# A change to a kernel

A Trainium2 kernel in raw Bass. Each change is traced through the code before it is run; then its result is given, and at the end why.

## The inputs

From the reference program:

~~~python
kernel_name = 'mk_cond_resid_d2_seqx_r2_609f6d'
_drawn_inputs = setup_inputs
def setup_inputs(seed: int=0):
    np.random.seed(seed)
    _w = jnp.asarray
    def _rec_inputs():
        import jax
        import jax.numpy as jnp
        _rk = jax.random.key(seed)
        x = -0.000125 + 0.9999 * jax.random.normal(jax.random.fold_in(_rk, 1), (2, 2048, 512), jnp.float32)
        _lenS = 2048 - jax.random.randint(jax.random.fold_in(_rk, 7), (2,), 0, max(1, 2048 // 4) + 1, jnp.int32)
        _lenS2 = 2048 - jax.random.randint(jax.random.fold_in(_rk, 8), (2,), 0, max(1, 2048 // 4) + 1, jnp.int32)
        cond_1024 = -0.00493535 + 1.00056 * jax.random.normal(jax.random.fold_in(_rk, 11), (2, 512), jnp.float32)
        return (x, cond_1024)
    x, cond_1024 = _rec_inputs()
    def _L0_cond_setup():
        import jax, jax.numpy as jnp
        import numpy as np
        N, T, D, H = (64, 256, 512, 512)
        key = jax.random.key(seed)
        k1, k2, k3, k4 = jax.random.split(key, 4)
        x = jax.random.normal(k1, (N, T, D), dtype=jnp.float32)
        h0 = jax.random.normal(k2, (N, H), dtype=jnp.float32)
        Wx = jax.random.normal(k3, (D, H), dtype=jnp.float32) / np.sqrt(D)
        Wh = jax.random.normal(k4, (H, H), dtype=jnp.float32) / np.sqrt(H)
        b = jnp.zeros((H,), dtype=jnp.float32)
        return {'x': x, 'h0': h0, 'Wx': Wx, 'Wh': Wh, 'b': b}
    _L0_cond_all = _L0_cond_setup()
    _L0_cond_in = {k: v for k, v in _L0_cond_all.items() if k in ('Wx', 'Wh', 'b')}
    del _L0_cond_all
    def _L1_cond_setup():
        import jax, jax.numpy as jnp
        import numpy as np
        N, T, D, H = (64, 256, 512, 512)
        key = jax.random.key(seed)
        k1, k2, k3, k4 = jax.random.split(key, 4)
        x = jax.random.normal(k1, (N, T, D), dtype=jnp.float32)
        h0 = jax.random.normal(k2, (N, H), dtype=jnp.float32)
        Wx = jax.random.normal(k3, (D, H), dtype=jnp.float32) / np.sqrt(D)
        Wh = jax.random.normal(k4, (H, H), dtype=jnp.float32) / np.sqrt(H)
        b = jnp.zeros((H,), dtype=jnp.float32)
        return {'x': x, 'h0': h0, 'Wx': Wx, 'Wh': Wh, 'b': b}
    _L1_cond_all = _L1_cond_setup()
    _L1_cond_in = {k: v for k, v in _L1_cond_all.items() if k in ('Wx', 'Wh', 'b')}
    del _L1_cond_all
    return {'x': x, 'cond_1024': cond_1024, 'L0_cond_Wx': _L0_cond_in['Wx'], 'L0_cond_Wh': _L0_cond_in['Wh'], 'L0_cond_b': _L0_cond_in['b'], 'L1_cond_Wx': _L1_cond_in['Wx'], 'L1_cond_Wh': _L1_cond_in['Wh'], 'L1_cond_b': _L1_cond_in['b']}
def setup_inputs(seed=0):
    import zlib
    import numpy as np
    out = dict(_drawn_inputs(seed))
    spreads = {'L0_cond_b': (0.0, 0.1), 'L1_cond_b': (0.0, 0.1)}
    factors = {'cond_1024': 3.199}
    for name, (base, spread) in spreads.items():
        noise = np.random.default_rng([zlib.crc32(name.encode()), seed]).standard_normal(out[name].shape)
        drawn = base * np.exp(spread * noise) if base else spread * noise
        out[name] = jnp.asarray(drawn.astype(out[name].dtype))
    for name, factor in factors.items():
        out[name] = (out[name] * factor).astype(out[name].dtype)
    return out
~~~

## The kernel

This version passes the check below.

~~~python
import concourse.bass as bass
from concourse import mybir
from contextlib import ExitStack
def residual_rnn_pair(nc, x_t, cond_t, wx0, wh0, b0, wx1, wh1, b1, out_t):
    fp32 = mybir.dt.float32
    fp16 = mybir.dt.float16
    ALU = mybir.AluOpType
    ACT = mybir.ActivationFunctionType
    AX = mybir.AxisListType
    P = 128
    D = wx0.shape[0]
    M = D // P
    B = cond_t.shape[1] // M
    U = 16
    CW = M * U * B
    C = x_t.shape[1] // CW
    S = 2
    HI, LO = 0, 1
    NW = 32
    H = 2
    V = 8
    PARTS = (slice(0, 12), slice(12, U))
    BANK = 512
    GROUP = U * S * B
    MH = M // H
    L = (0, 1)
    WSCALE = 4096.0
    BPARTS = 3
    STORES = [32, 32, 32, 16, 8, 4, 2, 1, 1]
    assert sum(STORES) == C
    B_STEPS = 3 * BPARTS - 1
    W_BLOCKS = [(kind, k) for kind in ("x", "h") for k in range(M)]
    assert len(W_BLOCKS) + BPARTS < U
    wx, wh, bias = (wx0, wx1), (wh0, wh1), (b0, b1)
    with ExitStack() as ctx:
        def sb(name, shape, dt):
            return ctx.enter_context(nc.sbuf_tensor(name, shape, dt))
        def sem(name):
            return ctx.enter_context(nc.semaphore(name))
        def per_layer(make, name, *args):
            return [make(f"{name}{l}", *args) for l in L]
        X = sb("X", [P, C * CW], fp32)
        cond = sb("cond", [P, M * B], fp32)
        w_f32 = {(kind, l): sb(f"w_f32_{kind}{l}", [P, M, D], fp32) for l in L for kind in ("x", "h")}
        w_part = {(kind, l): sb(f"w_part_{kind}{l}", [P, M, S, D], fp16) for l in L for kind in ("x", "h")}
        b_f32 = per_layer(sb, "b_f32_", [P, P], fp32)
        b_rest = per_layer(sb, "b_rest_", [P, P], fp32)
        b_tmp = per_layer(sb, "b_tmp_", [P, P], fp16)
        b_part = per_layer(sb, "b_part_", [P, P], fp16)
        b_select = sb("b_select", [P, M, U, B], fp16)
        x_part = per_layer(sb, "x_part_", [P, M, U, S, B], fp16)
        h_wide = per_layer(sb, "h_wide_", [P, M, NW], fp16)
        h_part = [h[:, :, 0:S * B].rearrange("p m (s b) -> p m s b", s=S) for h in h_wide]
        h_chunk = per_layer(sb, "h_chunk_", [P, M, U, B], fp32)
        z_sum = per_layer(sb, "z_sum_", [P, M, B], fp32)
        banks = ctx.enter_context(nc.psum_tensor("banks", [P, (H + 1) * len(L) * BANK], fp32))
        def z_bank(l, h):
            return (l * (H + 1) + H * h) * BANK
        def xw_bank(l):
            return (l * (H + 1) + 1) * BANK
        def xw_at(l, m):
            return xw_bank(l) + m * GROUP
        def z_terms(l, h, u):
            first, second = sorted((z_bank(l, h), xw_at(l, h * MH) + u * S * B))
            return bass.AP(banks, first, [[(H + 1) * len(L) * BANK, P], [GROUP, MH], [1, B],
                                         [second - first, 2], [B, S]])
        cond_loaded = sem("cond_loaded")
        x_first_loaded = sem("x_first_loaded")
        x_rest_loaded = sem("x_rest_loaded")
        b_loaded = per_layer(sem, "b_loaded_")
        wx_loaded = [[sem(f"wx_loaded_{l}_{h}") for h in range(H)] for l in L]
        wh_loaded = [[sem(f"wh_loaded_{l}_{h}") for h in range(H)] for l in L]
        zeroed = sem("zeroed")
        select_step = sem("select_step")
        wx_hi = per_layer(sem, "wx_hi_")
        wh_hi = per_layer(sem, "wh_hi_")
        wx_ready = per_layer(sem, "wx_ready_")
        wh_ready = per_layer(sem, "wh_ready_")
        b_step = sem("b_step")
        h0_hi = sem("h0_hi")
        x_hi = per_layer(sem, "x_hi_")
        x_ready = per_layer(sem, "x_ready_")
        proj_done = per_layer(sem, "proj_done_")
        z_ready = [[sem(f"z_ready_{l}_{h}") for h in range(H)] for l in L]
        sum_ready = [[sem(f"sum_ready_{l}_{h}") for h in range(H)] for l in L]
        tanh_done = [[sem(f"tanh_done_{l}_{h}") for h in range(H)] for l in L]
        h_ready = [[sem(f"h_ready_{l}_{h}") for h in range(H)] for l in L]
        h_used = [[sem(f"h_used_{l}_{part}") for part in range(len(PARTS))] for l in L]
        pool_waited = sem("pool_waited")
        stored = sem("stored")
        def half(h):
            return slice(h * MH, (h + 1) * MH)
        def steps_done(turn, u):
            return turn * U + (u + 1)
        def chunks_done(c):
            return (c + 1) * U
        def used(l, c, part):
            return (c + 1 + l) * U + (PARTS[part].start + 1)
        block = ctx.enter_context(nc.Block())
        FIRST = 2 * CW
        @block.sync
        def _(sp):
            def load_weights(kind, l, w, loaded):
                for h in range(H):
                    sp.dma_start(w_f32[kind, l][:, half(h), :],
                                 w[l].rearrange("(k p) n -> p k n", p=P)[:, half(h), :]).then_inc(loaded[l][h], 16)
            def load_bias(l):
                for part in range(BPARTS):
                    sp.dma_start(b_f32[l][32 * part:32 * part + M, :],
                                 bias[l].rearrange("(m p) -> m p", p=P)).then_inc(b_loaded[l], 16)
            load_weights("x", 0, wx, wx_loaded)
            sp.dma_start(X[:, 0:FIRST], x_t[:, 0:FIRST]).then_inc(x_first_loaded, 16)
            sp.wait_ge(zeroed, 1)
            load_bias(0)
            sp.dma_start(cond[:, :], cond_t).then_inc(cond_loaded, 16)
            load_weights("h", 0, wh, wh_loaded)
            load_bias(1)
            load_weights("x", 1, wx, wx_loaded)
            load_weights("h", 1, wh, wh_loaded)
            sp.dma_start(X[:, FIRST:], x_t[:, FIRST:]).then_inc(x_rest_loaded, 16)
            c = 0
            for n in STORES:
                sp.wait_ge(h_used[1][-1], used(1, c + n - 1, len(PARTS) - 1))
                sp.dma_start(out_t[:, c * CW:(c + n) * CW], X[:, c * CW:(c + n) * CW]).then_inc(stored, 16)
                c += n
            sp.wait_ge(stored, 16 * len(STORES))
        @block.gpsimd
        def _(pool):
            nc.gpsimd.memset(b_select[:, :, :, :], 0.0).then_inc(select_step, 1)
            for part in range(BPARTS):
                pool.wait_ge(select_step, part + 1)
                nc.gpsimd.affine_select(out=b_select[:, :, :, :], in_=b_select[:, :, :, :], compare_op=ALU.not_equal,
                                        fill=WSCALE, base=-32 * part, pattern=[[-1, M], [0, U], [0, B]],
                                        channel_multiplier=1).then_inc(select_step, 1)
            def chunk(c):
                return X[:, bass.ds(c * CW, CW)].rearrange("p (m u b) -> p m u b", m=M, u=U)
            def wait_apart(what, value):
                pool.wait_ge(what, value)
                pool.sem_inc(pool_waited, 1)
            def split_x0(c):
                nc.gpsimd.tensor_copy(x_part[0][:, :, :, HI, :], chunk(c)).then_inc(x_hi[0], 1)
                wait_apart(x_hi[0], c + 1)
                nc.gpsimd.tensor_tensor(x_part[0][:, :, :, LO, :], chunk(c), x_part[0][:, :, :, HI, :],
                                        ALU.subtract).then_inc(x_ready[0], U)
            def add_states(l, c, part):
                now = PARTS[part]
                nc.gpsimd.tensor_tensor(chunk(c)[:, :, now, :], chunk(c)[:, :, now, :], h_chunk[l][:, :, now, :],
                                        ALU.add).then_inc(h_used[l][part], U)
            def split_x1(c, part):
                now = PARTS[part]
                wait_apart(tanh_done[0][-1], steps_done(c, now.stop - 1))
                nc.gpsimd.tensor_tensor(x_part[1][:, :, now, HI, :], chunk(c)[:, :, now, :], h_chunk[0][:, :, now, :],
                                        ALU.add).then_inc(x_hi[1], 1)
                add_states(0, c, part)
                wait_apart(h_used[0][part], used(0, c, part))
                wait_apart(x_hi[1], c * len(PARTS) + part + 1)
                nc.gpsimd.tensor_tensor(x_part[1][:, :, now, LO, :], chunk(c)[:, :, now, :], x_part[1][:, :, now, HI, :],
                                        ALU.subtract).then_inc(x_ready[1], now.stop - now.start)
            def turn(c, split0=True, layer0=True, layer1=True):
                if split0:
                    wait_apart(proj_done[0], c + 1)
                    split_x0(c + 1)
                if layer0:
                    if not isinstance(c, int) or c >= 1:
                        wait_apart(proj_done[1], c)
                    for part in range(len(PARTS)):
                        split_x1(c, part)
                if layer1:
                    for part, now in enumerate(PARTS):
                        wait_apart(tanh_done[1][-1], steps_done(c, now.stop - 1))
                        add_states(1, c - 1, part)
            for l in L:
                for part in range(len(PARTS)):
                    pool.sem_inc(h_used[l][part], used(l, -1, part))
            for h in range(H):
                pool.sem_inc(z_ready[1][h], U)
                pool.sem_inc(sum_ready[1][h], U)
                pool.sem_inc(tanh_done[1][h], U)
            pool.wait_ge(x_first_loaded, 16)
            split_x0(0)
            pool.wait_ge(cond_loaded, 16)
            pool.wait_ge(zeroed, 1)
            start = cond[:, :].rearrange("p (m b) -> p m b", m=M)
            for l in L:
                nc.gpsimd.tensor_copy(h_part[l][:, :, HI, :], start).then_inc(h0_hi, 1)
            for l in L:
                pool.wait_ge(h0_hi, l + 1)
                for h in range(H):
                    nc.gpsimd.tensor_tensor(h_part[l][:, half(h), LO, :], start[:, half(h), :],
                                            h_part[l][:, half(h), HI, :], ALU.subtract).then_inc(h_ready[l][h], l * U + 1)
            turn(0, layer1=False)
            pool.wait_ge(x_rest_loaded, 16)
            with pool.Fori(1, C - 1) as c:
                turn(c)
            turn(C - 1, split0=False)
            pool.sem_inc(x_ready[0], U)
            turn(C, split0=False, layer0=False)
        @block.scalar
        def _(act):
            def convert_weights(l, kind, k):
                loaded, done = (wx_loaded, wx_hi) if kind == "x" else (wh_loaded, wh_hi)
                if k % MH == 0:
                    act.wait_ge(loaded[l][k // MH], 16)
                nc.scalar.activation(w_part[kind, l][:, k, HI, :], w_f32[kind, l][:, k, :], ACT.Copy,
                                     scale=WSCALE).then_inc(done[l], 1)
            for kind, k in W_BLOCKS:
                convert_weights(0, kind, k)
            def step(l, turn, u):
                for part, now in enumerate(PARTS):
                    if u == now.start:
                        act.wait_ge(h_used[l][part], steps_done(turn, u))
                for h in range(H):
                    act.wait_ge(sum_ready[l][h], steps_done(turn, u))
                    nc.scalar.activation(h_part[l][:, half(h), HI, :], z_sum[l][:, half(h), :], ACT.Tanh,
                                         scale=1.0 / WSCALE)
                    nc.scalar.activation(h_chunk[l][:, half(h), u, :], z_sum[l][:, half(h), :], ACT.Tanh,
                                         scale=1.0 / WSCALE).then_inc(tanh_done[l][h], 1)
            for u in range(U):
                step(0, 0, u)
                if u < len(W_BLOCKS):
                    convert_weights(1, *W_BLOCKS[u])
            with act.Fori(1, C) as c:
                for u in range(U):
                    step(0, c, u)
                    step(1, c, u)
            for u in range(U):
                step(1, C, u)
        @block.vector
        def _(dve):
            for l in L:
                nc.vector.memset(b_f32[l][:, :], 0.0)
                nc.vector.memset(b_part[l][:, :], 0.0)
                last = nc.vector.memset(h_wide[l][:, :, :], 0.0)
            last.then_inc(zeroed, 1)
            def split_bias(l, part):
                step = l * B_STEPS + 3 * part
                if part == 0:
                    dve.wait_ge(b_loaded[l], 16 * BPARTS)
                rest = b_rest[l] if part else b_f32[l]
                if part:
                    dve.wait_ge(b_step, step)
                nc.vector.tensor_copy(b_tmp[l][:, :], rest[:, :]).then_inc(b_step, 1)
                dve.wait_ge(b_step, step + 1)
                rows = slice(32 * part, 32 * part + M)
                nc.vector.tensor_copy(b_part[l][rows, :], b_tmp[l][rows, :]).then_inc(b_step, 1)
                if part < BPARTS - 1:
                    nc.vector.tensor_tensor(b_rest[l][:, :], rest[:, :], b_tmp[l][:, :],
                                            ALU.subtract).then_inc(b_step, 1)
            def split_weights(l, kind, k):
                hi, done = (wx_hi, wx_ready) if kind == "x" else (wh_hi, wh_ready)
                dve.wait_ge(hi[l], k + 1)
                nc.vector.scalar_tensor_tensor(
                    out=w_part[kind, l][:, k, LO, :], in0=w_f32[kind, l][:, k, :], scalar=WSCALE,
                    in1=w_part[kind, l][:, k, HI, :], op0=ALU.mult, op1=ALU.subtract).then_inc(done[l], 1)
            for kind, k in W_BLOCKS[:M]:
                split_weights(0, kind, k)
            for part in range(BPARTS):
                split_bias(0, part)
            for kind, k in W_BLOCKS[M:]:
                split_weights(0, kind, k)
            def split_layer1(u):
                if 1 <= u <= len(W_BLOCKS):
                    split_weights(1, *W_BLOCKS[u - 1])
                if 0 < u - len(W_BLOCKS) <= BPARTS:
                    split_bias(1, u - len(W_BLOCKS) - 1)
            registers = [dve.alloc_register(f"due_{n}") for n in range(2)]
            def count(turn, u):
                if isinstance(turn, int):
                    return steps_done(turn, u)
                dve.reg_mov(registers[u % 2], steps_done(turn, u))
                return dve.snap(registers[u % 2])
            def steps(layers, turn, behind=None):
                due = count(turn, 0)
                for u in range(U):
                    now = due
                    for l in layers:
                        for h in range(H):
                            dve.wait_ge(z_ready[l][h], now)
                            nc.vector.tensor_reduce(z_sum[l][:, half(h), :], z_terms(l, h, u), AX.XY,
                                                    ALU.add).then_inc(sum_ready[l][h], 1)
                        if l == layers[-1] and u + 1 < U:
                            due = count(turn, u + 1)
                        for h in range(H):
                            dve.wait_ge(tanh_done[l][h], now)
                            nc.vector.tensor_tensor(h_part[l][:, half(h), LO, :], h_chunk[l][:, half(h), u, :],
                                                    h_part[l][:, half(h), HI, :],
                                                    ALU.subtract).then_inc(h_ready[l][h], 1)
                    if behind:
                        behind(u)
            steps((0,), 0, behind=split_layer1)
            with dve.Fori(1, C) as c:
                steps(L, c)
            steps((1,), C)
        @block.tensor
        def _(pe):
            def project(l):
                into = banks[:, xw_bank(l):xw_bank(l) + M * GROUP]
                last = nc.tensor.matmul(into.rearrange("p (m u s b) -> p m u s b", m=M, u=U, s=S)[:, :, :, HI, :],
                                        b_part[l][:, :], b_select[:, :, :, :],
                                        start=True, stop=False, skip_group_check=True)
                for m in range(M):
                    for k in range(M):
                        for w in range(S):
                            last = nc.tensor.matmul(
                                banks[:, xw_at(l, m):xw_at(l, m) + GROUP],
                                w_part["x", l][:, k, w, m * P:(m + 1) * P],
                                x_part[l][:, k, :, :, :].rearrange("p u s b -> p (u s b)"),
                                start=False, stop=(m, k, w) == (M - 1, M - 1, S - 1), skip_group_check=True)
                last.then_inc(proj_done[l], 1)
            def step(l, n):
                for hk in range(H):
                    pe.wait_ge(h_ready[l][hk], n + 1)
                    for h in range(H):
                        for m in range(MH):
                            at = z_bank(l, h) + m * GROUP
                            for k in range(hk * MH, (hk + 1) * MH):
                                for w in range(S):
                                    last = nc.tensor.matmul(
                                        banks[:, at:at + NW],
                                        w_part["h", l][:, k, w, (h * MH + m) * P:(h * MH + m + 1) * P],
                                        h_wide[l][:, k, :], start=(hk, m, k, w) == (0, 0, 0, 0),
                                        stop=(hk, m, k, w) == (H - 1, MH - 1, M - 1, S - 1), skip_group_check=True)
                        if hk == H - 1:
                            last.then_inc(z_ready[l][h], 1)
            pe.wait_ge(select_step, 1 + BPARTS)
            pe.wait_ge(b_step, B_STEPS)
            pe.wait_ge(wx_ready[0], M)
            pe.wait_ge(x_ready[0], chunks_done(0))
            project(0)
            pe.wait_ge(wh_ready[0], M)
            for t in range(U):
                step(0, t)
            pe.wait_ge(x_ready[0], chunks_done(1))
            pe.wait_ge(sum_ready[0][-1], U)
            project(0)
            pe.wait_ge(b_step, 2 * B_STEPS)
            pe.wait_ge(wx_ready[1], M)
            pe.wait_ge(wh_ready[1], M)
            end = pe.alloc_register("end")
            with nc.Fori(1, C, engines=(mybir.EngineType.PE,)) as c:
                begin = pe.snap(c * U)
                pe.wait_ge(x_ready[1], chunks_done(c - 1))
                pe.wait_ge(sum_ready[1][-1], begin)
                project(1)
                pe.reg_mov(end, begin + U)
                with nc.Fori(begin, end, V, engines=(mybir.EngineType.PE,)) as n:
                    for v in range(V):
                        step(0, n + v)
                        step(1, n + v)
                pe.wait_ge(x_ready[0], chunks_done(c + 1))
                pe.wait_ge(sum_ready[0][-1], begin + U)
                project(0)
            pe.wait_ge(x_ready[1], chunks_done(C - 1))
            pe.wait_ge(sum_ready[1][-1], C * U)
            project(1)
            for u in range(U):
                step(1, C * U + u)
def kernel(x, cond_1024, L0_cond_Wx, L0_cond_Wh, L0_cond_b, L1_cond_Wx, L1_cond_Wh, L1_cond_b):
    import numpy as np
    import concourse.bacc as bacc
    from concourse.bass_utils import run_bass_kernel_spmd
    P, U = 128, 16
    x, cond = np.asarray(x), np.asarray(cond_1024)
    B, T, D = x.shape
    M, C = D // P, T // U
    x_t = x.reshape(B, C, U, M, P).transpose(4, 1, 3, 2, 0).reshape(P, -1)
    cond_t = cond.reshape(B, M, P).transpose(2, 1, 0).reshape(P, -1)
    arrays = {"x_t": x_t, "cond_t": cond_t, "wx0": L0_cond_Wx, "wh0": L0_cond_Wh, "b0": L0_cond_b,
              "wx1": L1_cond_Wx, "wh1": L1_cond_Wh, "b1": L1_cond_b}
    arrays = {name: np.ascontiguousarray(a) for name, a in arrays.items()}
    nc = bacc.Bacc("TRN2", target_bir_lowering=False, num_devices=1)
    ins = [nc.dram_tensor(name, a.shape, mybir.dt.from_np(a.dtype), kind="ExternalInput").ap()
           for name, a in arrays.items()]
    out_t = nc.dram_tensor("out_t", x_t.shape, mybir.dt.float32, kind="ExternalOutput").ap()
    residual_rnn_pair(nc, *ins, out_t)
    r = run_bass_kernel_spmd(nc, [arrays], core_ids=[0])
    got = r.results[0]["out_t"]
    return np.ascontiguousarray(got.reshape(P, C, M, U, B).transpose(4, 1, 3, 2, 0).reshape(B, T, D))
~~~

## The check

Each version is built for the chip and then run in the instruction-level simulator with its race detector on. The run must end, and the outputs must be finite and agree with the reference within bounds. A version can fail by a data race, a semaphore race, a deadlock, NaN or inf, wrong values, a read of memory that it has not written, or a refusal by the build. The simulator fills memory that was never written with NaN and refuses most reads of bytes that still belong to an earlier tile.

## Change 1, to the kernel above

~~~diff
--- before.py
+++ after.py
@@ -19,7 +19,7 @@
     NW = 32
     H = 2
     V = 8
-    PARTS = (slice(0, 12), slice(12, U))
+    PARTS = tuple(slice(u, u + 4) for u in range(0, U, 4))
     BANK = 512
     GROUP = U * S * B
     MH = M // H
@@ -49,8 +49,10 @@
         b_part = per_layer(sb, "b_part_", [P, P], fp16)
         b_select = sb("b_select", [P, M, U, B], fp16)
         x_part = per_layer(sb, "x_part_", [P, M, U, S, B], fp16)
-        h_wide = per_layer(sb, "h_wide_", [P, M, NW], fp16)
-        h_part = [h[:, :, 0:S * B].rearrange("p m (s b) -> p m s b", s=S) for h in h_wide]
+        x_next = sb("x_next", [P, M, U, B], fp32)
+        x_sum = sb("x_sum", [P, M, U, B], fp32)
+        h_wide = [[sb(f"h_wide_{l}_{odd}", [P, M, NW], fp16) for odd in range(2)] for l in L]
+        h_part = [[h[:, :, 0:S * B].rearrange("p m (s b) -> p m s b", s=S) for h in hs] for hs in h_wide]
         h_chunk = per_layer(sb, "h_chunk_", [P, M, U, B], fp32)
         z_sum = per_layer(sb, "z_sum_", [P, M, B], fp32)
         banks = ctx.enter_context(nc.psum_tensor("banks", [P, (H + 1) * len(L) * BANK], fp32))
@@ -78,7 +80,9 @@
         wh_ready = per_layer(sem, "wh_ready_")
         b_step = sem("b_step")
         h0_hi = sem("h0_hi")
-        x_hi = per_layer(sem, "x_hi_")
+        x0_hi = sem("x0_hi")
+        x1_next = sem("x1_next")
+        x1_sums = sem("x1_sums")
         x_ready = per_layer(sem, "x_ready_")
         proj_done = per_layer(sem, "proj_done_")
         z_ready = [[sem(f"z_ready_{l}_{h}") for h in range(H)] for l in L]
@@ -138,24 +142,32 @@
                 pool.wait_ge(what, value)
                 pool.sem_inc(pool_waited, 1)
             def split_x0(c):
-                nc.gpsimd.tensor_copy(x_part[0][:, :, :, HI, :], chunk(c)).then_inc(x_hi[0], 1)
-                wait_apart(x_hi[0], c + 1)
+                nc.gpsimd.tensor_copy(x_part[0][:, :, :, HI, :], chunk(c)).then_inc(x0_hi, 1)
+                wait_apart(x0_hi, c + 1)
                 nc.gpsimd.tensor_tensor(x_part[0][:, :, :, LO, :], chunk(c), x_part[0][:, :, :, HI, :],
                                         ALU.subtract).then_inc(x_ready[0], U)
-            def add_states(l, c, part):
-                now = PARTS[part]
-                nc.gpsimd.tensor_tensor(chunk(c)[:, :, now, :], chunk(c)[:, :, now, :], h_chunk[l][:, :, now, :],
-                                        ALU.add).then_inc(h_used[l][part], U)
+            def fetch_x1(c):
+                wait_apart(h_used[0][-1], used(0, c - 1, len(PARTS) - 1))
+                nc.gpsimd.tensor_copy(x_next[:, :, :, :], chunk(c)).then_inc(x1_next, 1)
+                pool.wait_ge(x1_next, c + 1)
             def split_x1(c, part):
                 now = PARTS[part]
-                wait_apart(tanh_done[0][-1], steps_done(c, now.stop - 1))
-                nc.gpsimd.tensor_tensor(x_part[1][:, :, now, HI, :], chunk(c)[:, :, now, :], h_chunk[0][:, :, now, :],
-                                        ALU.add).then_inc(x_hi[1], 1)
-                add_states(0, c, part)
+                parts_done = c * len(PARTS) + (part + 1)
+                pool.wait_ge(tanh_done[0][-1], steps_done(c, now.stop - 1))
+                nc.gpsimd.tensor_tensor(x_part[1][:, :, now, HI, :], x_next[:, :, now, :], h_chunk[0][:, :, now, :],
+                                        ALU.add).then_inc(x1_sums, 1)
+                nc.gpsimd.tensor_tensor(x_sum[:, :, now, :], x_next[:, :, now, :], h_chunk[0][:, :, now, :],
+                                        ALU.add).then_inc(x1_sums, 1)
+                pool.wait_ge(x1_sums, 2 * parts_done)
+                nc.gpsimd.tensor_tensor(x_part[1][:, :, now, LO, :], x_sum[:, :, now, :], x_part[1][:, :, now, HI, :],
+                                        ALU.subtract).then_inc(x_ready[1], now.stop - now.start)
+                nc.gpsimd.tensor_copy(chunk(c)[:, :, now, :], x_sum[:, :, now, :]).then_inc(h_used[0][part], U)
+            def add_states(c, part):
+                now = PARTS[part]
+                wait_apart(tanh_done[1][-1], steps_done(c + 1, now.stop - 1))
                 wait_apart(h_used[0][part], used(0, c, part))
-                wait_apart(x_hi[1], c * len(PARTS) + part + 1)
-                nc.gpsimd.tensor_tensor(x_part[1][:, :, now, LO, :], chunk(c)[:, :, now, :], x_part[1][:, :, now, HI, :],
-                                        ALU.subtract).then_inc(x_ready[1], now.stop - now.start)
+                nc.gpsimd.tensor_tensor(chunk(c)[:, :, now, :], chunk(c)[:, :, now, :], h_chunk[1][:, :, now, :],
+                                        ALU.add).then_inc(h_used[1][part], U)
             def turn(c, split0=True, layer0=True, layer1=True):
                 if split0:
                     wait_apart(proj_done[0], c + 1)
@@ -163,12 +175,12 @@
                 if layer0:
                     if not isinstance(c, int) or c >= 1:
                         wait_apart(proj_done[1], c)
+                    fetch_x1(c)
                     for part in range(len(PARTS)):
                         split_x1(c, part)
                 if layer1:
-                    for part, now in enumerate(PARTS):
-                        wait_apart(tanh_done[1][-1], steps_done(c, now.stop - 1))
-                        add_states(1, c - 1, part)
+                    for part in range(len(PARTS)):
+                        add_states(c - 1, part)
             for l in L:
                 for part in range(len(PARTS)):
                     pool.sem_inc(h_used[l][part], used(l, -1, part))
@@ -182,12 +194,12 @@
             pool.wait_ge(zeroed, 1)
             start = cond[:, :].rearrange("p (m b) -> p m b", m=M)
             for l in L:
-                nc.gpsimd.tensor_copy(h_part[l][:, :, HI, :], start).then_inc(h0_hi, 1)
+                nc.gpsimd.tensor_copy(h_part[l][0][:, :, HI, :], start).then_inc(h0_hi, 1)
             for l in L:
                 pool.wait_ge(h0_hi, l + 1)
                 for h in range(H):
-                    nc.gpsimd.tensor_tensor(h_part[l][:, half(h), LO, :], start[:, half(h), :],
-                                            h_part[l][:, half(h), HI, :], ALU.subtract).then_inc(h_ready[l][h], l * U + 1)
+                    nc.gpsimd.tensor_tensor(h_part[l][0][:, half(h), LO, :], start[:, half(h), :],
+                                            h_part[l][0][:, half(h), HI, :], ALU.subtract).then_inc(h_ready[l][h], l * U + 1)
             turn(0, layer1=False)
             pool.wait_ge(x_rest_loaded, 16)
             with pool.Fori(1, C - 1) as c:
@@ -211,7 +223,7 @@
                         act.wait_ge(h_used[l][part], steps_done(turn, u))
                 for h in range(H):
                     act.wait_ge(sum_ready[l][h], steps_done(turn, u))
-                    nc.scalar.activation(h_part[l][:, half(h), HI, :], z_sum[l][:, half(h), :], ACT.Tanh,
+                    nc.scalar.activation(h_part[l][(u + 1) % 2][:, half(h), HI, :], z_sum[l][:, half(h), :], ACT.Tanh,
                                          scale=1.0 / WSCALE)
                     nc.scalar.activation(h_chunk[l][:, half(h), u, :], z_sum[l][:, half(h), :], ACT.Tanh,
                                          scale=1.0 / WSCALE).then_inc(tanh_done[l][h], 1)
@@ -230,7 +242,8 @@
             for l in L:
                 nc.vector.memset(b_f32[l][:, :], 0.0)
                 nc.vector.memset(b_part[l][:, :], 0.0)
-                last = nc.vector.memset(h_wide[l][:, :, :], 0.0)
+                for h in h_wide[l]:
+                    last = nc.vector.memset(h[:, :, :], 0.0)
             last.then_inc(zeroed, 1)
             def split_bias(l, part):
                 step = l * B_STEPS + 3 * part
@@ -280,10 +293,11 @@
                                                     ALU.add).then_inc(sum_ready[l][h], 1)
                         if l == layers[-1] and u + 1 < U:
                             due = count(turn, u + 1)
+                        made = h_part[l][(u + 1) % 2]
                         for h in range(H):
                             dve.wait_ge(tanh_done[l][h], now)
-                            nc.vector.tensor_tensor(h_part[l][:, half(h), LO, :], h_chunk[l][:, half(h), u, :],
-                                                    h_part[l][:, half(h), HI, :],
+                            nc.vector.tensor_tensor(made[:, half(h), LO, :], h_chunk[l][:, half(h), u, :],
+                                                    made[:, half(h), HI, :],
                                                     ALU.subtract).then_inc(h_ready[l][h], 1)
                     if behind:
                         behind(u)
@@ -307,21 +321,23 @@
                                 x_part[l][:, k, :, :, :].rearrange("p u s b -> p (u s b)"),
                                 start=False, stop=(m, k, w) == (M - 1, M - 1, S - 1), skip_group_check=True)
                 last.then_inc(proj_done[l], 1)
-            def step(l, n):
-                for hk in range(H):
-                    pe.wait_ge(h_ready[l][hk], n + 1)
-                    for h in range(H):
-                        for m in range(MH):
-                            at = z_bank(l, h) + m * GROUP
-                            for k in range(hk * MH, (hk + 1) * MH):
-                                for w in range(S):
-                                    last = nc.tensor.matmul(
-                                        banks[:, at:at + NW],
-                                        w_part["h", l][:, k, w, (h * MH + m) * P:(h * MH + m + 1) * P],
-                                        h_wide[l][:, k, :], start=(hk, m, k, w) == (0, 0, 0, 0),
-                                        stop=(hk, m, k, w) == (H - 1, MH - 1, M - 1, S - 1), skip_group_check=True)
-                        if hk == H - 1:
-                            last.then_inc(z_ready[l][h], 1)
+            def step(l, n, odd):
+                def multiply(hk, *blocks):
+                    for m in blocks:
+                        at = z_bank(l, m // MH) + m % MH * GROUP
+                        for k in range(hk * MH, (hk + 1) * MH):
+                            for w in range(S):
+                                last = nc.tensor.matmul(
+                                    banks[:, at:at + NW], w_part["h", l][:, k, w, m * P:(m + 1) * P],
+                                    h_wide[l][odd][:, k, :], start=(hk, m % MH, k, w) == (0, 0, 0, 0),
+                                    stop=(hk, m % MH, k, w) == (H - 1, MH - 1, M - 1, S - 1), skip_group_check=True)
+                    return last
+                pe.wait_ge(h_ready[l][0], n + 1)
+                multiply(0, 0, 1, 2)
+                pe.wait_ge(h_ready[l][1], n + 1)
+                multiply(1, 0, 1).then_inc(z_ready[l][0], 1)
+                multiply(0, 3)
+                multiply(1, 2, 3).then_inc(z_ready[l][1], 1)
             pe.wait_ge(select_step, 1 + BPARTS)
             pe.wait_ge(b_step, B_STEPS)
             pe.wait_ge(wx_ready[0], M)
@@ -329,7 +345,7 @@
             project(0)
             pe.wait_ge(wh_ready[0], M)
             for t in range(U):
-                step(0, t)
+                step(0, t, t % 2)
             pe.wait_ge(x_ready[0], chunks_done(1))
             pe.wait_ge(sum_ready[0][-1], U)
             project(0)
@@ -345,8 +361,8 @@
                 pe.reg_mov(end, begin + U)
                 with nc.Fori(begin, end, V, engines=(mybir.EngineType.PE,)) as n:
                     for v in range(V):
-                        step(0, n + v)
-                        step(1, n + v)
+                        step(0, n + v, v % 2)
+                        step(1, n + v, v % 2)
                 pe.wait_ge(x_ready[0], chunks_done(c + 1))
                 pe.wait_ge(sum_ready[0][-1], begin + U)
                 project(0)
@@ -354,7 +370,7 @@
             pe.wait_ge(sum_ready[1][-1], C * U)
             project(1)
             for u in range(U):
-                step(1, C * U + u)
+                step(1, C * U + u, u % 2)
 def kernel(x, cond_1024, L0_cond_Wx, L0_cond_Wh, L0_cond_b, L1_cond_Wx, L1_cond_Wh, L1_cond_b):
     import numpy as np
     import concourse.bacc as bacc
~~~

### Trace

1. The hunks in order.
   - `PARTS` goes from two slices to four slices of 4.
   - `x_next` and `x_sum` are new fp32 buffers. `h_wide`/`h_part` become two buffers per layer.
   - Semaphores: `x_hi` goes; `x0_hi`, `x1_next`, `x1_sums` come; `h_used` grows to 4 per layer.
   - Pool: `split_x0` is renamed onto `x0_hi`; `fetch_x1` is new; `split_x1` is rebuilt; `add_states` now serves layer 1 only; `turn` is adapted.
   - Pool's initial state goes into `h_part[l][0]`.
   - ACT and DVE write parity `(u + 1) % 2`; DVE clears four `h_wide` buffers.
   - PE `step` takes `odd`, and its matmul order becomes (0; 0,1,2), (1; 0,1), (0; 3), (1; 2,3). Its callers pass a parity.

2. Constants: B=2, D=512, M=4, U=16, CW=128, C=128, GROUP=64, MH=2, S=2. z banks are 0 and 2 for layer 0, 3 and 5 for layer 1; projection banks are 1 and 4. New SBUF bytes are 512+512 per partition plus two more `h_wide` of 256, so space is no concern. The semaphore count stays below the 256 on the core, of which some are reserved.

3. Do the `h_used` counts fit four parts? Part starts are 0, 4, 8, 12. Initially `used(l, -1, part)` = 16l + start + 1, giving 1, 5, 9, 13 for layer 0 and 17, 21, 25, 29 for layer 1. ACT at `u == now.start` waits `turn*16 + start + 1`: turn 0 of layer 0 asks 1, 5, 9, 13, met at once; turn 1 asks 17, 21, 25, 29, which need one `U` increment for chunk 0. Layer 1 in turn 1 asks 17..29, initial; in turn 2 asks 33..45, after chunk 0's layer-1 add. The values agree.

4. Can the reader of `h_chunk[0]` be overtaken by ACT? `h_used[0][part]` is now incremented by the copy into `chunk(c)`. That copy follows `pool.wait_ge(x1_sums, 2 * parts_done)`, so both sums that read `h_chunk[0]` are complete. For c=0 the waits are 2, 4, 6, 8; for c=1 they are 10, 12, 14, 16; the last, c=127, ends at 1024. Two increments precede each wait. This closes it.

5. `x_next`: written by `tensor_copy(x_next..., chunk(c)).then_inc(x1_next, 1)`, then `wait_ge(x1_next, c + 1)`, before any sum reads it. Overwriting it in the next chunk comes after all `x1_sums` waits of the previous one.
   `chunk(0)` is loaded by then, because `x_first_loaded` was waited for before `split_x0(0)` and FIRST covers two chunks. From turn 1 on `x_rest_loaded` has been waited for.

6. `x_sum`: the LO subtraction and the write-back copy both read it after the `x1_sums` wait. The next chunk rewrites it after `fetch_x1` waited for `used(0, c-1, 3)` = 16c+13, the completion of the last copy; earlier parts' reads stand ahead of that copy in Pool's queue. The Trainium skill warns that the Pool cores are not ordered against each other, each serving its own 16 partitions. All operands here keep the same 128 partitions, so no core reads another core's partition, and the read-after-write pairs carry waits besides.

7. Is `chunk(c)` written while still read? Readers are `split_x0(c)` one turn earlier and the fetch. The fetch is waited for by `x1_next`; the older subtraction stands ahead of the fetch in Pool's queue, so that wait covers it too. `add_states(c-1, part)` waits `used(0, c-1, part)`, completion of the copy into those bytes, before the in-place add. SP waits for `h_used[1][3]` alone; each core finishes parts 0 to 2 before part 3, and completion needs all cores, so the store sees all four parts.

8. `x_part[1]`: HI and LO are written after `wait_apart(proj_done[1], c)`, so the previous projection has read them. `x_ready[1]` gains 4 × 4 = 16 per chunk, matching `chunks_done`. LO needs HI: covered by `x1_sums`. HI is fp16 of the same sum that `x_sum` holds in fp32, so the split is right.

9. Deadlock? Pool turn c does layer 0 of chunk c, then layer 1 of chunk c-1, as before. ACT step (0, c, 12) needs the chunk c-1 part 3 copy, which needs only `tanh_done[0]` at 16c. ACT step (1, c, 0) needs chunk c-2's layer-1 add, done in Pool turn c-1 after that turn's layer-0 parts, all of whose tanh values ACT produced in turn c-1. `fetch_x1` waits only for an earlier Pool instruction. In the final turn, `add_states(127, part)` waits `steps_done(128, ...)`, supplied by ACT's last loop. No cycle appears.

10. Parity: PE reads `odd = v % 2` with `begin` a multiple of 16 and V=8, so it equals n % 2. ACT and DVE at u write `(u+1) % 2`; u=0 reads buffer 0, where Pool put `cond`; u=15 writes buffer 0 for the next turn's u=0. Layer 1 starts at n=16, buffer 0. The tail columns 4..31 of both buffers are cleared by the new memset loop, whose last instruction increments `zeroed`; Pool waits for that before the initial `h_ready`, so PE reads written bytes.

11. PE now releases `z_ready[l][0]` before `multiply(0, 3)` and `multiply(1, 2, 3)`, which still read the old state. Can ACT overwrite it? ACT writes the other parity. It returns to this parity only after the next step's `z_ready[l][0]`, and the Trainium skill states that matmuls start and complete in program order, so the older reads have finished. DVE's LO write is behind the same `tanh_done`. The double buffering closes this suspicion.

12. Accumulation in the second half's bank: block 2 in `multiply(0, 0, 1, 2)` has `m % MH == 0`, so k=0, w=0 starts and clears that bank's bits. Block 3 lies at +64 and has no start; its columns are clear, so its first matmul overwrites and the rest add, as the Trainium skill gives for `first_mm`. Nothing else writes that bank in between. Each block receives k=0..3 and w=0,1 exactly once. Stop falls on block 1 and on block 3.

13. PSUM collisions: after `z_ready[l][0]` DVE reads bank z(l,0) and the projection bank, while PE writes z(l,1) and then the other layer's banks. PE's next step of this layer waits `h_ready[l][0]`, which DVE increments after both reduces in its in-order queue. That covers block 2's start as well. `project` still waits for `sum_ready[l][-1]`. No overlap is found.

14. Operands: Pool's new instructions touch SBUF only, in fp32 and fp16. Instructions with a run-time address (`chunk(c)`) still use `wait_apart` before them where a wait is needed; the plain waits sit ahead of static operands. `2 * parts_done` multiplies an integer by a loop expression from the left, and more run-time values appear in Pool's loop. The printed lines show no limit that either breaks.

15. Weighing: the riskiest new access is the late matmul reading of the first half's state after `z_ready[l][0]`, closed by `h_part[l][(u + 1) % 2]`. The next is the in-place add after the write-back copy, closed by `wait_apart(h_used[0][part], used(0, c, part))`. The remaining risk is a build refusal over Pool's expressions or registers. The forecast is a pass.

Verdict before the run: it passes the check (chance of passing: 87 in 100).

### Result

The version passed the check. It also gave the right result on a Trainium2 chip.

## Why change 1 passed

A near version failed with a data race:

~~~text
RaceCondition: Single-core race (core 0)
WRITE(h_wide_0) without proper synchronization with prior op READ(h_wide_0) which is PE instruction #55, but this WRITE is only synchronized with PE instructions through #53.
Prior Instruction I-1597 :  PE Matmult out=[dt.float32@banks_set+1088:[[3072, 128], [1, 32]]] in=[dt.float16@h_wide_0_set:[[128, 128], [1, 32]], dt.float16@w_part_h0_set+896:[[4096, 128], [1, 128]]] start_tensor_calc=False stop_tensor_calc=False tile_size=(128, 128) tile_position=(0, 0) 
[cut]
~~~

From that version to this one (the hunks that bear on the fault; 4 others are left out):

~~~diff
--- before.py
+++ after.py
@@ -52,6 +52,6 @@
         x_next = sb("x_next", [P, M, U, B], fp32)
         x_sum = sb("x_sum", [P, M, U, B], fp32)
-        h_wide = per_layer(sb, "h_wide_", [P, M, NW], fp16)
-        h_part = [h[:, :, 0:S * B].rearrange("p m (s b) -> p m s b", s=S) for h in h_wide]
+        h_wide = [[sb(f"h_wide_{l}_{odd}", [P, M, NW], fp16) for odd in range(2)] for l in L]
+        h_part = [[h[:, :, 0:S * B].rearrange("p m (s b) -> p m s b", s=S) for h in hs] for hs in h_wide]
         h_chunk = per_layer(sb, "h_chunk_", [P, M, U, B], fp32)
         z_sum = per_layer(sb, "z_sum_", [P, M, B], fp32)
@@ -224,5 +224,5 @@
                 for h in range(H):
                     act.wait_ge(sum_ready[l][h], steps_done(turn, u))
-                    nc.scalar.activation(h_part[l][:, half(h), HI, :], z_sum[l][:, half(h), :], ACT.Tanh,
+                    nc.scalar.activation(h_part[l][(u + 1) % 2][:, half(h), HI, :], z_sum[l][:, half(h), :], ACT.Tanh,
                                          scale=1.0 / WSCALE)
                     nc.scalar.activation(h_chunk[l][:, half(h), u, :], z_sum[l][:, half(h), :], ACT.Tanh,
@@ -293,8 +294,9 @@
                         if l == layers[-1] and u + 1 < U:
                             due = count(turn, u + 1)
+                        made = h_part[l][(u + 1) % 2]
                         for h in range(H):
                             dve.wait_ge(tanh_done[l][h], now)
-                            nc.vector.tensor_tensor(h_part[l][:, half(h), LO, :], h_chunk[l][:, half(h), u, :],
-                                                    h_part[l][:, half(h), HI, :],
+                            nc.vector.tensor_tensor(made[:, half(h), LO, :], h_chunk[l][:, half(h), u, :],
+                                                    made[:, half(h), HI, :],
                                                     ALU.subtract).then_inc(h_ready[l][h], 1)
                     if behind:
@@ -320,5 +322,5 @@
                                 start=False, stop=(m, k, w) == (M - 1, M - 1, S - 1), skip_group_check=True)
                 last.then_inc(proj_done[l], 1)
-            def step(l, n):
+            def step(l, n, odd):
                 def multiply(hk, *blocks):
                     for m in blocks:
@@ -328,5 +330,5 @@
                                 last = nc.tensor.matmul(
                                     banks[:, at:at + NW], w_part["h", l][:, k, w, m * P:(m + 1) * P],
-                                    h_wide[l][:, k, :], start=(hk, m % MH, k, w) == (0, 0, 0, 0),
+                                    h_wide[l][odd][:, k, :], start=(hk, m % MH, k, w) == (0, 0, 0, 0),
                                     stop=(hk, m % MH, k, w) == (H - 1, MH - 1, M - 1, S - 1), skip_group_check=True)
                     return last
@@ -344,5 +346,5 @@
             pe.wait_ge(wh_ready[0], M)
             for t in range(U):
-                step(0, t)
+                step(0, t, t % 2)
             pe.wait_ge(x_ready[0], chunks_done(1))
             pe.wait_ge(sum_ready[0][-1], U)
~~~

The reordered `step` could most easily have broken on the old state. `multiply(1, 0, 1).then_inc(z_ready[l][0], 1)` releases the reduce and the tanh while `multiply(0, 3)` still has the old first-half state to read. `multiply(1, 2, 3)` reads the second half, which is rewritten only after `z_ready[l][1]`.

The line that keeps it right is the write to `h_part[l][(u + 1) % 2]`, matched by PE's read of `h_wide[l][odd]`. That parity is rewritten one step later, after a `z_ready[l][0]` carried by a later matmul. The Trainium skill states that matmuls start and complete in program order, so the late reads are over.

The near version had one `h_wide` per layer. Its message names a read of `h_wide_0` by the matmul into `banks` at 1088, which is z bank 2 (1024) plus `GROUP` 64, block 3. Weight offset 896 is 512 + 384: k=0, LO, block 3. That is the second matmul of `multiply(0, 3)`. The layer-0 projection has 33 matmuls and the first step 12 + 8 up to `z_ready[0][0]`, so 53; the read is the 55th, matching the message if the numbering counts matmuls from 1. The writer is not named; likely it is ACT's HI tanh of the first half, whose only PE ordering comes through `sum_ready[0][0]`.

The deciding rule, no unordered write over a pending read, comes from the message.

The trace in hindsight. Step 11 decided it: it asked whether ACT overtakes the late reads and closed it by parity and matmul order, the fault the near version shows.

Step 9 is false in "needs only `tanh_done[0]` at 16c": that copy also follows the `x1_sums` wait, `fetch_x1`, and that Pool turn's `proj_done` waits. The absence of a cycle stands.

Step 14 is false in "still use `wait_apart` before them where a wait is needed": the write-back copy to `chunk(c)` needs the sum, and that wait is the plain `pool.wait_ge(x1_sums, 2 * parts_done)`, with the LO subtraction between.

Step 14's doubt about Pool's run-time expressions rested on unseen builder limits; the successful build settles it. The chip run gave the right result.

To carry over. When a matmul order is changed so that a semaphore fires before the last read of an operand, list the matmuls after the increment and check that the writer it releases targets another buffer until a later matmul's increment.
